# A change to a kernel

A Trainium2 kernel in raw Bass. Each change is traced through the code before it is run; then its result is given, and at the end why.

## The inputs

The reference program's inputs, by name, type and shape:

~~~text
x: float32 [625, 1024]
src: int32 [20000]
dst: int32 [20000]
edge_type_2: int32 [20000]
L0_gnn_ln_weight: float32 [1024]
L0_gnn_W_rel: float32 [2, 1024, 286]
L0_gnn_W_root: float32 [1024, 286]
L0_gnn_conv_bias: float32 [286]
L0_gnn_wo_weight: float32 [286, 1024]
L0_ffn_rW: float32 [1024, 8]
L0_ffn_rb: float32 [8]
L0_ffn_W1: float32 [8, 1024, 256]
L0_ffn_b1: float32 [8, 256]
L0_ffn_W2: float32 [8, 256, 1024]
L0_ffn_b2: float32 [8, 1024]
L0_ffn_sW1: float32 [2, 1024, 256]
L0_ffn_sb1: float32 [2, 256]
L0_ffn_sW2: float32 [2, 256, 1024]
L0_ffn_sb2: float32 [2, 1024]
~~~

## The kernel

This version passes the check below. Parts that the changes do not touch are left out, as marked.

~~~python
import concourse.bass as bass
from concourse import mybir
from contextlib import ExitStack
F32 = mybir.dt.float32
F32R = mybir.dt.float32r
F16 = mybir.dt.float16
I32 = mybir.dt.int32
U32 = mybir.dt.uint32
ALU = mybir.AluOpType
ACT = mybir.ActivationFunctionType
AX = mybir.AxisListType
class Tally:
    def __init__(self, sem):
        self.sem, self.n, self.off = sem, 0, 0
    def mark(self, ins):
        ins.then_inc(self.sem, 1)
        self.n += 1
        return self.n + self.off
    def now(self):
        return self.n + self.off
def window_regs(eng, win, NW, at, G):
    first = eng.value_load(win[0:1, bass.ds(at, 1)], min_val=0, max_val=G - 1)
    number = eng.value_load(win[0:1, bass.ds(NW + at, 1)], min_val=1, max_val=G)
    before = eng.value_load(win[0:1, bass.ds(2 * NW + at, 1)], min_val=0, max_val=NW * G)
    return first, number, before
def program(nc, x, src, dst, rel, ln_w, w_rel, w_root, conv_b, wo, rw, rb, w1, b1, w2, b2, sw1, sb1, sw2, sb2, out):
    N, D = x.shape
    E = src.shape[0]
    R, _, F = w_rel.shape
    NE, _, HID = w1.shape
    NS = sw1.shape[0]
    NX = NE + NS
    P = 128
    T = -(-N // P)
    rows = [min(P, N - t * P) for t in range(T)]
    KD = D // P
    KH = HID // P
    NP = 628
    NL = NP // 2
    CE = 125
    CG = 4
    EG = CG * CE
    G = E // EG
    assert G * EG == E
    KEYS = R * N
    WK = 126
    WD = WK // R
    NW = -(-KEYS // WK)
    ND = NW * WD
    assert NW * WK <= 2048
    NSRC = T * P
    FK = 96
    KF = -(-F // FK)
    frows = [min(FK, F - k * FK) for k in range(KF)]
    DH = D // 2
    ctx = ExitStack()
    with ctx:
        def sb(name, shape, dt=F32):
            return ctx.enter_context(nc.sbuf_tensor(name, shape, dt))
        def sem(name):
            return ctx.enter_context(nc.semaphore(name))
        xt = sb("xt", [P, 2, KD, NP], F32R)
        y_acc = sb("y_acc", [P, T, D])
        ident = sb("ident", [P, P])
        W_REL, W_ROOT, W_O = R * KD * F, KD * F, KF * D
        UNIT = KD * HID
# ... lines 67 to 69 left out
        def cut(n):
            nonlocal at
            at += n
            return arena_r[:, at - n:at]
        rel_hl = [cut(W_REL).rearrange("p (r k f) -> p r k f", r=R, k=KD) for _ in range(2)]
# ... lines 75 to 90 left out
        SLOT = KD * F
        raw = sb("raw", [P, 2 * SLOT])
        slot = [raw[:, i * SLOT:(i + 1) * SLOT] for i in range(2)]
        HF = F + 2
# ... lines 95 to 107 left out
        x3 = [work[:, i * D:(i + 1) * D] for i in range(2)]
# ... lines 109 to 119 left out
        rw_sb = sb("rw_sb", [P, KD, NE])
        rw_hl = sb("rw_hl", [P, KD, 2, NE], F32R)
        ident_r = sb("ident_r", [P, P], F32R)
# ... lines 123 to 156 left out
        ps = [ctx.enter_context(nc.psum_tensor(f"ps{i}", [P, 2, 512], F32)) for i in range(4)]
        def ps_rows(n):
            return ps[n % 2 if n < T else 1][:, :, :].rearrange("p a (b c) -> p (a b) c", c=P)
# ... lines 160 to 162 left out
        s_small = sem("s_small")
# ... lines 164 to 167 left out
        s_hi = sem("s_hi")
        s_lo = sem("s_lo")
# ... lines 170 to 193 left out
        s_h = sem("s_h")
        s_hs = sem("s_hs")
# ... lines 196 to 204 left out
        s_x3 = sem("s_xthree")
        s_rw = sem("s_rw")
        s_b1t = sem("s_b1t")
# ... lines 208 to 228 left out
        NG = 5
        NPAIR = NX // 2
        NRP = NE // 2
        def unit(pair, u):
            return NG + 4 * pair + u
        def w_slot(u):
            return (NG + u) % 2
        block = ctx.enter_context(nc.Block())
        @block.sync
        def _(sp):
            def load_x(t):
                sp.dma_start(y_acc[0:rows[t], t, :], x[t * P:t * P + rows[t], :]).then_inc(s_x[t], 16)
            def raw_free(n):
                if not isinstance(n, int) or n >= 2:
                    sp.wait_ge(s_lo, n - 1)
            load_x(0)
            load_x(1)
# ... lines 246 to 259 left out
            sp.dma_start(slot[0][0:frows[2], 0:D], wo[2 * FK:F, :]).then_inc(s_raw[0], 16)
            sp.dma_start(rw_sb[:, :, :], rw.rearrange("(k p) e -> p k e", p=P)).then_inc(s_small, 16)
            sp.dma_start(rb_row[:, :], rb.rearrange("(a n) -> a n", a=1).to_broadcast([P, NE])).then_inc(s_small, 16)
            sp.wait_ge(s_c, NW)
            sp.dma_start(b2_sb[0:NE, :], b2).then_inc(s_b2, 16)
            sp.dma_start(b2_sb[NE:NX, :], sb2).then_inc(s_b2, 16)
            def load_pair(w1s, w2s, pair):
                for u in range(4):
                    if isinstance(pair, int) and u < 2:
                        sp.wait_ge(*((s_slot1, 1) if w_slot(u) == 1 else (s_agg, T)))
                    raw_free(unit(pair, u))
                    s = w_slot(u)
                    if u < 2:
                        sp.dma_start(slot[s][:, 0:UNIT].rearrange("p (k n) -> p k n", k=KD),
                                     w1s(u)).then_inc(s_raw[s], 16)
                    else:
                        sp.dma_start(slot[s][:, 0:UNIT].rearrange("p (k n) -> p k n", k=KH),
                                     w2s(u - 2)).then_inc(s_raw[s], 16)
# ... lines 278 to 280 left out
            w2v = w2.rearrange("e (k p) n -> e p k n", p=P)
            with sp.Fori(0, NRP) as i:
                load_pair(lambda e: w1v[bass.ds(2 * i + e, 1)].rearrange("e p k n -> (e p) k n"),
                          lambda e: w2v[bass.ds(2 * i + e, 1)].rearrange("e p k n -> (e p) k n"), i + 1)
# ... lines 285 to 287 left out
            sp.wait_ge(s_out, 16 * T)
        N_CONST = 14
        def kf2(v, n):
            return v.rearrange("p (k n) -> p k n", k=n)
        gnn_units = [(kf2(slot[0], KD), rel_hl[0][:, 0], rel_hl[1][:, 0]),
                     (kf2(slot[1], KD), rel_hl[0][:, 1], rel_hl[1][:, 1]),
                     (kf2(slot[0], KD), root_hl[0], root_hl[1]),
                     (kf2(slot[1][0:FK, 0:2 * D], 2), wo_hl[0][0:FK, 0:2], wo_hl[1][0:FK, 0:2]),
                     (slot[0][0:frows[2], 0:D], wo_hl[0][0:frows[2], 2], wo_hl[1][0:frows[2], 2])]
        def group_of(first, j):
            return nc.s_assert_within(
                first + j, 0, G - 1, skip_runtime_bounds_check_because=
                "first + number is the end of the window's range, at most G whatever the keys are")
        @block.gpsimd
        def _(pool):
            k = Tally(s_const)
            k.mark(pool.memset(ident[:, :], 0.0))
            k.mark(pool.memset(tri[:, :], 0.0))
            k.mark(pool.iota(iota, [[1, NW * WK]], base=0, channel_multiplier=0,
# ... lines 307 to 329 left out
            def row_scale(t, n):
                r = rows[t]
                pool.wait_ge(s_mv, n + 1)
                own.mark(pool.tensor_scalar(rstd[0:r, t:t + 1], mv[0:r, t, 1:2], 1.0, 1e-5, ALU.mult, ALU.add))
                pool.wait_ge(s_p, own.n)
                own.mark(pool.tensor_tensor(rstd[0:r, t:t + 1], rstd[0:r, t:t + 1], minus_half[0:r, :], ALU.pow))
                pool.wait_ge(s_p, own.n)
                if n < T:
                    own.mark(pool.tensor_scalar(rstd_1[0:r, t:t + 1], rstd[0:r, t:t + 1], 1.0, 1.0,
                                                ALU.mult, ALU.add))
                pool.tensor_scalar(nmr[0:r, t:t + 1], mv[0:r, t, 0:1], rstd[0:r, t:t + 1], -1.0,
                                   ALU.mult, ALU.mult).then_inc(s_ln, 1)
            def unit_lo(n):
                raw_v, hi_v, lo_v = gnn_units[n]
                pool.wait_ge(s_hi, n + 1)
                pool.tensor_tensor(lo_v, raw_v, hi_v.bitcast(F32), ALU.subtract).then_inc(s_lo, 1)
            row_scale(0, 0)
            for t in range(T):
                r = rows[t]
                if t + 1 < T:
                    row_scale(t + 1, t + 1)
                pool.wait_ge(s_h0, t + 1)
                own.mark(pool.tensor_scalar(rms[0:r, t:t + 1], sumsq[0:r, t:t + 1], 1.0 / D, 1e-6,
                                            ALU.mult, ALU.add))
                pool.wait_ge(s_p, own.n)
                pool.tensor_tensor(rms[0:r, t:t + 1], rms[0:r, t:t + 1], minus_half[0:r, :],
                                   ALU.pow).then_inc(s_rms, 1)
                if t in (1, 2):
                    unit_lo(t - 1)
            for n in range(2, NG):
                unit_lo(n)
            pool.wait_ge(s_lo, NG)
            for t in range(T):
                pool.memset(h_rel[t][:, :, F:HF], 1.0).then_inc(s_ones, 1)
            for t in range(T):
                r = rows[t]
                pool.tensor_scalar(y_acc[0:r, t, :], y_acc[0:r, t, :], rstd_1[0:r, t:t + 1], nmr[0:r, t:t + 1],
                                   ALU.mult, ALU.add).then_inc(s_xh, 1)
            for t in range(T):
                row_scale(t, T + t)
        def unit_views(u):
            raw_v = slot[w_slot(u)][:, 0:UNIT]
            if u < 2:
                return [kf2(raw_v, KD)] + [w[:, u] for w in w1_hl]
            return [kf2(raw_v, KH)] + [w[:, u - 2] for w in w2_hl]
        def h_bank(t):
            return 3 - t % 2
        def projected(w):
            return (2 + w // R, w % R) if w < R * (T - 2) else (None, None)
        def agg_views(t):
            bank = ps[2 + t % 2][0:rows[t]]
            cut = 512 - (F + 1)
            return bank[:, 0, 0:F], [[(0, bank[:, 1, 0:F + 1])],
                                     [(0, bank[:, 1, F + 1:512]), (cut, bank[:, 0, F:2 * F + 1 - cut])]]
        def hidden_bank(pair, q):
            return ps[3 - q] if isinstance(pair, int) and pair == 0 and q < 2 else ps[q % 2]
        def wb_bank(e):
            return ps[(e + 1) % 2][:, :, :].rearrange("p a n -> p (a n)")
        def block_of(b):
            return b // 2, b % 2
        @block.scalar
        def _(act):
# ... lines 392 to 395 left out
            act.dma_start(b1_rows[NE * KH:NX * KH, :], sb1.rearrange("e (m p) -> (e m) p", p=P)).then_inc(s_b1, 16)
            def split_rows(t, n):
                act.wait_ge(s_xr, n + 1)
                act.activation(xt[:, 0, :, t * P:t * P + rows[t]],
                               ps_rows(n)[:, :, 0:rows[t]], ACT.Copy).then_inc(s_xhi, 1)
            def unit_hi(n):
                raw_v, hi_v, _ = gnn_units[n]
                act.wait_ge(s_raw[n % 2], 16 * (n // 2 + 1))
                act.activation(hi_v, raw_v, ACT.Copy).then_inc(s_hi, 1)
            def h_out(t):
                act.wait_ge(s_h, t + 1)
                act.wait_ge(s_lo, 3 if t < 2 else NG)
                act.activation(h_rel[t][0:rows[t], :, 0:F], ps[h_bank(t)][0:rows[t], :, 0:F], ACT.Copy).then_inc(s_hs, 1)
            for s in range(T + 1):
                if s < T:
                    t, r = s, rows[s]
                    act.wait_ge(s_ln, t + 1)
                    if t >= 2:
                        act.wait_ge(s_xr, t - 1)
                        act.wait_ge(s_n, t - 1)
                    v.mark(act.activation(h0[t % 2][0:r, :], y_acc[0:r, t, :], ACT.Identity,
                                          bias=nmr[0:r, t:t + 1], scale=rstd[0:r, t:t + 1]))
                    act.wait_ge(s_a, v.n)
                    act.activation(xn[t % 2][0:r, :], h0[t % 2][0:r, :], ACT.Square,
                                   accum_out=sumsq[0:r, t:t + 1]).then_inc(s_h0, 1)
                if s >= 1:
                    split_rows(s - 1, s - 1)
                if s in (1, 2, 4):
                    unit_hi(min(s - 1, 2))
                if s == 2:
                    act.wait_ge(s_bt, 1)
                    act.activation(b1_t[:, :], ps[2][:, 1, 0:NX * KH], ACT.Copy).then_inc(s_b1t, 1)
            h_out(0)
            unit_hi(3)
            h_out(1)
            unit_hi(4)
            act.wait_ge(s_small, 32)
            act.activation(rw_hl[:, :, 0, :], rw_sb[:, :, :], ACT.Copy).then_inc(s_rw, 1)
            act.activation(ident_r[:, :], ident[:, :], ACT.Copy).then_inc(s_b1t, 1)
            act.wait_ge(s_n, T)
            act.wait_ge(s_win, 2)
            def window_difs(w):
                first, number, before = window_regs(act, win, NW, w, G)
                with act.Fori(0, number) as j:
                    group = group_of(first, j)
                    for h in range(2):
                        act.wait_ge(s_eq[h], before + j + 1)
                        for c in (2 * h, 2 * h + 1):
                            ins = act.activation(key_dif[:, c, :], iota[0:CE, w * WK:(w + 1) * WK], ACT.Identity,
                                                 bias=key_t[:, c, bass.ds(group, 1)], scale=-1.0)
                        ins.then_inc(s_dif[h], 1)
            def window_out(w):
                u = w % 2
                act.wait_ge(s_c, w + 1)
                act.activation(a_t[:, 0:T - 1, :, w * WD:(w + 1) * WD],
                               ps[u][:, 0, 0:(T - 1) * WK].rearrange("p (s d r) -> p s r d", s=T - 1, r=R),
                               ACT.Copy)
                act.activation(a_t[:, T - 1, :, w * WD:(w + 1) * WD],
                               ps[u][:, 1, 0:WK].rearrange("p (d r) -> p r d", r=R), ACT.Copy).then_inc(s_at, 1)
                t, r = projected(w)
                if t is not None and r == R - 1:
                    h_out(t)
            for w in range(NW):
                window_difs(w)
                if w >= 1:
                    window_out(w - 1)
            window_out(NW - 1)
            def split_hi(pair, u):
                n = unit(pair, u)
                raw_v, hi_v, _ = unit_views(u)
                act.wait_ge(s_raw[w_slot(u)], 16 * ((n - w_slot(u)) // 2 + 1) if isinstance(pair, int)
                            else 16 * ((NG + u - w_slot(u)) // 2 + 1) + 32 * pair)
                if isinstance(pair, int) and pair == 0:
                    pass
                elif u < 2:
                    act.wait_ge(f_h, 2 * KH * pair)
                else:
                    act.wait_ge(f_y, 2 * T * pair)
                act.activation(hi_v, raw_v, ACT.Copy).then_inc(s_hi, 1)
            for s in range(T + 2):
                t = s - 2
                if 0 <= t < T:
                    r = rows[t]
                    act.wait_ge(s_ln, T + t + 1)
                    if t >= 2:
                        act.wait_ge(s_xr, T + t - 1)
                    act.activation(x3[t % 2][0:r, :], y_acc[0:r, t, :], ACT.Identity,
                                   bias=nmr[0:r, t:t + 1], scale=rstd[0:r, t:t + 1]).then_inc(s_x3, 1)
                t = s - 1
                if 0 <= t < T:
                    act.wait_ge(s_yt, t + 1)
                    if t >= 1:
                        act.wait_ge(s_o, t)
                    for k in range(KF):
                        ins = act.activation(yt_hl[0][0:frows[k], k, 0:rows[t]],
                                             ps[2 + t % 2][0:frows[k], 1, k * P:k * P + rows[t]], ACT.Copy)
                    ins.then_inc(s_yhi, 1)
                if s == T - 1:
                    split_hi(0, 0)
                if s < T:
                    r = rows[s]
                    act.wait_ge(s_m, s + 1)
                    act.activation(e_sb[0:r, :], m_sb[0:r, :], ACT.Exp).then_inc(s_e, 1)
                t = s - 2
                if 0 <= t < T:
                    split_rows(t, T + t)
            def hidden(pair, q, first_expert):
                hq = 2 * KH * pair + q
                act.wait_ge(f_h, hq + 1)
                act.wait_ge(f_lo, hq - 1) if not isinstance(hq, int) or hq >= 1 else None
                e = first_expert + q // KH
                col = b1_t[:, bass.ds(e * KH + q % KH, 1)] if not isinstance(e, int) else \
                    b1_t[:, e * KH + q % KH:e * KH + q % KH + 1]
                act.activation(g_sb[q % 2].rearrange("p (a n) -> p a n", a=2), hidden_bank(pair, q)[:, :, 0:NL],
                               ACT.Gelu, bias=col).then_inc(f_g, 1)
            def hidden_hi(pair, q):
                hq = 2 * KH * pair + q
                act.wait_ge(f_m, hq + 1)
                act.wait_ge(f_y, 2 * T * pair)
                act.activation(ht_hl[0][:, q, :], g_sb[q % 2], ACT.Copy).then_inc(f_hi, 1)
            def pair_act(pair, first_expert, last):
                if isinstance(pair, int) and pair == 0:
                    split_hi(0, 1)
                    act.wait_ge(s_gt, 1)
                    act.activation(g_t.rearrange("p (a n) -> p a n", a=2), ps[0][0:2 * NE, :, 0:NL],
                                   ACT.Copy).then_inc(s_gts, 1)
                split_hi(pair, 2)
                hidden(pair, 0, first_expert)
# ... lines 524 to 543 left out
            def wb_copy(e):
                act.wait_ge(s_wb, e + 1)
                act.activation(wb[:, e, 0:N + 1], wb_bank(e)[:, 0:N + 1], ACT.Copy).then_inc(s_wbs, 1)
            pair_act(0, NE, False)
            for e in range(6, NE):
# ... lines 549 to 553 left out
        def _(dve):
            v = Tally(s_v)
            def step(ins):
                v.mark(ins)
                dve.wait_ge(s_v, v.n)
# ... lines 559 to 566 left out
            def stats(t, n, ready, value):
                r = rows[t]
                dve.wait_ge(ready, value)
                for h in range(2):
                    v.mark(dve.bn_stats(st[0:r, h, :], y_acc[0:r, t, h * 512:(h + 1) * 512]))
                dve.wait_ge(s_v, v.n)
                dve.bn_aggr(mv[0:r, t, :], st[0:r, :, :]).then_inc(s_mv, 1)
                dve.wait_ge(s_mv, n + 1)
            def split_rows_lo(t, n):
                dve.wait_ge(s_xhi, n + 1)
                cols = slice(t * P, t * P + rows[t])
                dve.tensor_tensor(xt[:, 1, :, cols], ps_rows(n)[:, :, 0:rows[t]],
                                  xt[:, 0, :, cols].bitcast(F32), ALU.subtract).then_inc(s_xlo, 1)
            def ranges():
                dve.wait_ge(s_kt, 1)
                dve.tensor_copy(key_t, ps[2][0:CE, 0, 0:CG * G].rearrange("p (j g) -> p j g", j=CG))
                step(dve.tensor_copy(src_t, ps[2][0:CE, 0, CG * G:2 * CG * G].rearrange("p (j g) -> p j g", j=CG)))
                kmin, kmax = ps[3][0:NW, 0, 0:G], ps[3][0:NW, 0, G:2 * G]
                step(dve.tensor_scalar(act_a, kmax, first_key[:, :], None, ALU.is_ge))
                step(dve.scalar_tensor_tensor(act_a, kmin, last_key[:, :], act_a, ALU.is_le, ALU.mult))
                step(dve.tensor_tensor(act_b, act_a, down, ALU.mult))
                step(dve.tensor_tensor(act_a, act_a, up, ALU.mult))
                step(dve.tensor_reduce(rng[:, 0:1], act_b, AX.X, ALU.max))
                step(dve.tensor_reduce(rng[:, 1:2], act_a, AX.X, ALU.max))
                step(dve.tensor_scalar(rng[:, 2:3], rng[:, 0:1], -1.0, float(G), ALU.mult, ALU.add))
                step(dve.tensor_scalar(rng[:, 2:3], rng[:, 2:3], float(G - 1), None, ALU.min))
                step(dve.tensor_tensor(rng[:, 3:4], rng[:, 1:2], rng[:, 2:3], ALU.subtract))
                dve.tensor_scalar(rng[:, 3:4], rng[:, 3:4], 1.0, None, ALU.max).then_inc(s_rng, 1)
            for s in range(T + 2):
                if s < T:
                    stats(s, s, s_x[s], 16)
                t = s - 1
                if 0 <= t < T:
                    r = rows[t]
                    dve.wait_ge(s_rms, t + 1)
                    if t == 0:
                        dve.wait_ge(s_lnw, 32)
                    dve.scalar_tensor_tensor(xn[t % 2][0:r, :], h0[t % 2][0:r, :], rms[0:r, t:t + 1],
                                             lnw_row[0:r, :], ALU.mult, ALU.mult).then_inc(s_n, 1)
                t = s - 2
                if 0 <= t < T:
                    split_rows_lo(t, t)
                if s == 0:
                    ranges()
# ... lines 611 to 629 left out
            for w in range(NW):
                window_hots(w)
            dve.wait_ge(s_rw, 1)
            dve.tensor_tensor(rw_hl[:, :, 1, :], rw_sb[:, :, :], rw_hl[:, :, 0, :].bitcast(F32),
                              ALU.subtract).then_inc(s_rw, 1)
            def split_lo(pair, u):
                raw_v, hi_v, lo_v = unit_views(u)
                dve.wait_ge(s_hi, unit(pair, u) + 1)
                dve.tensor_tensor(lo_v, raw_v, hi_v.bitcast(F32), ALU.subtract).then_inc(s_lo, 1)
            for s in range(T + 2):
                t = s - 1
                if 0 <= t < T:
                    dve.wait_ge(s_yhi, t + 1)
                    for k in range(KF):
                        f, r = frows[k], rows[t]
                        ins = dve.tensor_tensor(yt_hl[1][0:f, k, 0:r], ps[2 + t % 2][0:f, 1, k * P:k * P + r],
                                                yt_hl[0][0:f, k, 0:r].bitcast(F32), ALU.subtract)
                    ins.then_inc(s_ylo, 1)
                if s == T - 1:
                    split_lo(0, 0)
                if s < T:
                    r = rows[s]
                    dve.wait_ge(s_agg, s + 1)
                    if s >= 1:
                        dve.wait_ge(s_yt, s)
                    root_o, agg_o = agg_views(s)
                    for k in range(R):
                        v.mark(dve.tensor_scalar(cnt[0:r, k:k + 1], agg_o[k][-1][1][:, -1:], 1.0, None, ALU.max))
                    step(dve.tensor_tensor(z_sb[0:r, :], root_o, bias_row[0:r, :], ALU.add))
                    step(dve.reciprocal(inv[0:r, :], cnt[0:r, :]))
                    for k in range(R):
                        for at, o in agg_o[k]:
                            n = min(at + o.shape[1], F) - at
                            v.mark(dve.scalar_tensor_tensor(z_sb[0:r, at:at + n], o[:, 0:n], inv[0:r, k:k + 1],
                                                            z_sb[0:r, at:at + n], ALU.mult, ALU.add))
                        dve.wait_ge(s_v, v.n)
                    dve.tensor_scalar(m_sb[0:r, :], z_sb[0:r, :], 0.0, None, ALU.min).then_inc(s_m, 1)
                    step(dve.tensor_scalar(z_sb[0:r, :], z_sb[0:r, :], 0.0, None, ALU.max))
                    dve.wait_ge(s_e, s + 1)
                    dve.scalar_tensor_tensor(z_sb[0:r, :], e_sb[0:r, :], -1.0, z_sb[0:r, :],
                                             ALU.add, ALU.add).then_inc(s_y, 1)
                t = s - 1
                if 0 <= t < T:
                    r = rows[t]
                    dve.wait_ge(s_o, t + 1)
                    dve.wait_ge(s_xh, t + 1)
                    dve.tensor_tensor(y_acc[0:r, t, :], y_acc[0:r, t, :],
                                      ps[0][0:r, :, :].rearrange("p a n -> p (a n)"), ALU.add).then_inc(s_x2, 1)
                    stats(t, T + t, s_x2, t + 1)
                t = s - 2
                if 0 <= t < T:
                    split_rows_lo(t, T + t)
            def route():
                dve.wait_ge(s_g, 1)
                for n in range(2):
                    for t in range(T):
                        r, c = rows[t], (2 * t + n) * NE
                        other = rb_row[0:r, :] if n == 0 else gate[0:r, t, :]
                        v.mark(dve.tensor_tensor(gate[0:r, t, :], ps[1][0:r, 0, c:c + NE], other, ALU.add))
                    dve.wait_ge(s_v, v.n)
                for t in range(T):
                    v.mark(dve.max(top[:, t, :], gate[:, t, :]))
                dve.wait_ge(s_v, v.n)
                for t in range(T):
                    v.mark(dve.max_index(top_i[:, t, :], top[:, t, :], gate[:, t, :]))
                dve.wait_ge(s_v, v.n)
                step(dve.tensor_tensor(gd[:, :], top[:, :, 1], top[:, :, 0], ALU.subtract))
                dve.tensor_copy(top_f[:, :, :], top_i[:, :, 0:2]).then_inc(s_gd, 1)
                dve.wait_ge(s_ge, 1)
                step(dve.tensor_scalar(gs[:, :], ge[:, :], 1.0, None, ALU.add))
                step(dve.reciprocal(pr[:, 0, :], gs[:, :]))
                step(dve.tensor_tensor(pr[:, 1, :], pr[:, 0, :], ge[:, :], ALU.mult))
                ei = e_idx[:, :].rearrange("p (a e) -> p a e", a=1).to_broadcast([P, T, NE])
                for j in range(2):
                    tf = top_f[:, :, j:j + 1].to_broadcast([P, T, NE])
                    pj = pr[:, j, :].rearrange("p (t a) -> p t a", a=1).to_broadcast([P, T, NE])
                    step(dve.tensor_tensor(hot[:, j], tf, ei, ALU.is_equal))
                    step(dve.tensor_tensor(hot[:, j], hot[:, j], pj, ALU.mult))
                step(dve.memset(w_sb[:, :, NE:NX], 1.0 / NS))
                dve.tensor_tensor(w_sb[:, :, 0:NE], hot[:, 0], hot[:, 1], ALU.add).then_inc(s_w, 1)
                dve.wait_ge(s_w, 1)
                step(dve.tensor_copy(w_hl[:, 0], w_sb[:, :, :]))
                dve.tensor_tensor(w_hl[:, 1], w_sb[:, :, :], w_hl[:, 0].bitcast(F32), ALU.subtract).then_inc(s_wr, 1)
            def hidden_scale(pair, q, e):
                hq = 2 * KH * pair + q
                dve.wait_ge(f_g, hq + 1)
                if e is None:
                    dve.tensor_scalar(g_sb[q % 2], g_sb[q % 2], 1.0 / NS, None, ALU.mult).then_inc(f_m, 1)
                else:
                    row = wb[:, bass.ds(e + q // KH, 1), :].rearrange("p a n -> p (a n)") \
                        if not isinstance(e, int) else wb[:, e + q // KH, :]
                    dve.tensor_tensor(g_sb[q % 2], g_sb[q % 2], row, ALU.mult).then_inc(f_m, 1)
            def hidden_lo(pair, q):
                hq = 2 * KH * pair + q
                dve.wait_ge(f_hi, hq + 1)
                dve.tensor_tensor(ht_hl[1][:, q, :], g_sb[q % 2], ht_hl[0][:, q, :].bitcast(F32),
                                  ALU.subtract).then_inc(f_lo, 1)
            def add_block(pair, b):
                t, h = block_of(b)
                n = 2 * T * pair + b
                dve.wait_ge(f_y, n + 1)
                dve.wait_ge(f_acc, n - 2 * T + 1) if not isinstance(pair, int) or pair > 0 else None
                dve.tensor_tensor(y_acc[0:rows[t], t, h * DH:(h + 1) * DH], y_acc[0:rows[t], t, h * DH:(h + 1) * DH],
                                  ps[2 + b % 4 // 2][0:rows[t], b % 2, :], ALU.add).then_inc(f_acc, 1)
            def pair_dve(pair, e, last):
                split_lo(pair, 2)
                for q in range(2):
                    hidden_scale(pair, q, e)
                for q in range(2):
                    hidden_lo(pair, q)
                split_lo(pair, 3)
                if e is None:
                    route()
                for q in range(2, 4):
                    hidden_scale(pair, q, e)
                for q in range(2, 4):
                    hidden_lo(pair, q)
                if e is None:
                    dve.wait_ge(s_wt, 1)
                    dve.tensor_copy(w_t[:, 0:N], ps[0][0:NX, :, :].rearrange("p a n -> p (a n)")[:, 0:N]) \
                       .then_inc(s_wts, 1)
                for b in range(2 * T):
                    add_block(pair, b)
                    if not last and b in (1, 4):
                        split_lo(pair + 1, b // 3)
            step(dve.memset(wb[:, :, N + 1:NP], 0.0))
            split_lo(0, 1)
            pair_dve(0, None, False)
            dve.wait_ge(s_wbs, NE)
            with dve.Fori(0, NRP - 1) as i:
                pair_dve(i + 1, 2 * i, False)
            pair_dve(NRP, 2 * NRP - 2, True)
        @block.tensor
        def _(pe):
            def hilo(out_ap, parts, start=True, stop=True):
                n = 3 * len(parts)
                k = 0
                for (lh, ll), (rh, rl) in parts:
                    for a, b in ((lh, rh), (lh, rl), (ll, rh)):
                        ins = pe.matmul(out_ap, a, b, start=start and k == 0, stop=stop and k == n - 1)
                        k += 1
                return ins
# ... lines 772 to 783 left out
            pe.wait_ge(s_b1, 32)
            pe.transpose(ps[2][:, 1, 0:NX * KH], b1_rows[:, :], ident[0:NX * KH, 0:NX * KH]).then_inc(s_bt, 1)
            def rows_t(source, ready, t, n):
                pe.wait_ge(ready, t + 1)
                if n >= 2:
                    pe.wait_ge(s_xlo, n - 1 if n < T else n)
                for k in range(KD):
                    ins = pe.transpose(ps_rows(n)[:, k, 0:rows[t]], source[t % 2][0:rows[t], k * P:(k + 1) * P],
                                       ident[0:rows[t], 0:rows[t]])
                ins.then_inc(s_xr, 1)
# ... lines 794 to 798 left out
            pe.matmul(ps[3][0:1, 1, 2 * NW:3 * NW], rng[:, 3:4], tri[:, :], start=True, stop=True).then_inc(s_rt, 1)
            def project(t, r):
                cols = slice(t * P, t * P + rows[t])
                return hilo(ps[h_bank(t)][0:rows[t], r, 0:F],
                            [((xt[:, 0, k, cols], xt[:, 1, k, cols]), (rel_hl[0][:, r, k], rel_hl[1][:, r, k]))
                             for k in range(KD)])
            for t in range(2, T):
                rows_t(xn, s_n, t, t)
                if t < 4:
                    pe.wait_ge(s_xlo, t - 1)
                    if t == 2:
                        pe.wait_ge(s_win, 1)
                        pe.wait_ge(s_lo, R)
                    else:
                        pe.wait_ge(s_b1t, 1)
                    for r in range(R):
                        ins = project(t - 2, r)
                    ins.then_inc(s_h, 1)
            pe.wait_ge(s_xlo, T)
            def window_counts(w):
                first, number, before = window_regs(pe, win, NW, w, G)
                u = w % 2
                if w >= 2:
                    pe.wait_ge(s_at, w - 1)
                full, last = ps[u][:, 0, 0:(T - 1) * WK], ps[u][:, 1, 0:WK]
                for o in (full, last):
                    pe.matmul(o, zeros[:, 0:P], zeros[:, 0:o.shape[1]], start=True, stop=False)
                with pe.Fori(0, number) as j:
                    for h in range(2):
                        pe.wait_ge(s_hot[h], before + j + 1)
                        for c in (2 * h, 2 * h + 1):
                            for s in range(T):
                                o = full[:, s * WK:(s + 1) * WK] if s < T - 1 else last
                                ins = pe.matmul(o, src_hot[c][:, s * P:(s + 1) * P], key_hot[:, c, :],
                                                start=False, stop=False)
                        ins.then_inc(s_used[h], 1)
                for o in (full, last):
                    ins = pe.matmul(o, zeros[:, 0:P], zeros[:, 0:o.shape[1]], start=False, stop=True)
                ins.then_inc(s_c, 1)
            for w in range(NW):
                window_counts(w)
                t, r = projected(w)
                if t is not None:
                    if t >= 2:
                        pe.wait_ge(s_hs, t - 1)
                    ins = project(t, r)
                    if r == R - 1:
                        ins.then_inc(s_h, 1)
            def root(t, whole=True):
                if t >= 2:
                    pe.wait_ge(s_ylo, t - 1)
                cols = slice(t * P, t * P + rows[t])
                hilo(agg_views(t)[0], [((xt[:, 0, k, cols], xt[:, 1, k, cols]), (root_hl[0][:, k], root_hl[1][:, k]))
                                       for k in range(KD)], start=whole, stop=whole)
            def aggregate(t, r, tiles, start=True, stop=True):
                cols = slice(t * P, t * P + rows[t])
                for at, o in agg_views(t)[1][r]:
                    for s in tiles:
                        ins = pe.matmul(o, a_t[0:rows[s], s, r, cols], h_rel[s][0:rows[s], r, at:at + o.shape[1]],
                                        start=start and s == tiles[0], stop=stop and s == tiles[-1])
                return ins
            def elu_t(t):
                pe.wait_ge(s_y, t + 1)
                for k in range(KF):
                    ins = pe.transpose(ps[2 + t % 2][0:frows[k], 1, k * P:k * P + rows[t]],
                                       z_sb[0:rows[t], k * FK:k * FK + frows[k]], ident[0:rows[t], 0:rows[t]])
                ins.then_inc(s_yt, 1)
            def output(t):
                pe.wait_ge(s_ylo, t + 1)
                if t >= 1:
                    pe.wait_ge(s_x2, t)
                for h in range(2):
                    ins = hilo(ps[0][0:rows[t], h, :],
                               [((yt_hl[0][0:frows[k], k, 0:rows[t]], yt_hl[1][0:frows[k], k, 0:rows[t]]),
                                 (wo_hl[0][0:frows[k], k, h * DH:(h + 1) * DH],
                                  wo_hl[1][0:frows[k], k, h * DH:(h + 1) * DH])) for k in range(KF)])
                ins.then_inc(s_o, 1)
            def gates(a):
                for k in range(KD):
                    for n in range(2):
                        ins = pe.matmul(ps[0][0:2 * NE, a, 0:NL], rw_hl[:, k, :, :].rearrange("p a e -> p (a e)"),
                                        xt[:, n, k, a * NL:(a + 1) * NL],
                                        start=(k == 0 and n == 0), stop=(k == KD - 1 and n == 1))
                return ins
            def up_half(pair, e, m, a):
                return hilo(hidden_bank(pair, KH * e + m)[:, a, 0:NL],
                            [((w1_hl[0][:, e, k, m * P:(m + 1) * P], w1_hl[1][:, e, k, m * P:(m + 1) * P]),
                              (xt[:, 0, k, a * NL:(a + 1) * NL], xt[:, 1, k, a * NL:(a + 1) * NL]))
                             for k in range(KD)])
            pe.wait_ge(s_lo, NG)
            pe.wait_ge(s_at, NW)
            pe.wait_ge(s_hs, T)
            pe.wait_ge(s_ones, T)
            slot0, slot1 = (0, 1, 2), (3, 4)
            for s in range(T - 1):
                root(s)
                aggregate(s, 0, slot0 + slot1)
                if s >= 1:
                    elu_t(s - 1)
                aggregate(s, 1, slot0 + slot1).then_inc(s_agg, 1)
                if s >= 1:
                    output(s - 1)
                if s >= 2:
                    rows_t(x3, s_x3, s - 2, T + s - 2)
            pe.wait_ge(s_ylo, T - 2)
            banks = [ps[2 + (T - 1) % 2][0:rows[-1], a, :] for a in range(2)]
            for bank in banks:
                pe.matmul(bank, zeros[:, 0:rows[-1]], zeros[:, :], start=True, stop=False)
            for r in range(R):
                ins = aggregate(T - 1, r, slot1, start=False, stop=False)
            ins.then_inc(s_slot1, 1)
            root(T - 1, whole=False)
            aggregate(T - 1, 0, slot0, start=False, stop=False)
            elu_t(T - 2)
            aggregate(T - 1, 1, slot0, start=False, stop=False)
            for bank in banks:
                ins = pe.matmul(bank, zeros[:, 0:rows[-1]], zeros[:, :], start=False, stop=True)
            ins.then_inc(s_agg, 1)
            output(T - 2)
            rows_t(x3, s_x3, T - 3, 2 * T - 3)
            assert NL <= (T - 2) * P
            pe.wait_ge(s_xlo, 2 * T - 2)
            pe.wait_ge(s_lo, unit(0, 0) + 1)
            up_half(0, 0, 0, 0)
            elu_t(T - 1)
            rows_t(x3, s_x3, T - 2, 2 * T - 2)
            output(T - 1)
            up_half(0, 0, 1, 0)
            pe.wait_ge(s_rw, 2)
            pe.wait_ge(s_x2, T)
            gates(0)
            rows_t(x3, s_x3, T - 1, 2 * T - 1)
            pe.wait_ge(s_xlo, 2 * T)
            gates(1).then_inc(s_gt, 1)
# ... lines 933 to 939 left out
            def up_expert(pair, e):
                pe.wait_ge(s_lo, unit(pair, e) + 1)
                for m in range(KH):
                    q = KH * e + m
                    hq = 2 * KH * pair + q
                    if not isinstance(pair, int):
                        pe.wait_ge(f_g, hq - 1)
                    elif m == 1:
                        pe.wait_ge(s_gd, 1)
                    for a in range(2):
                        ins = up_half(pair, e, m, a)
                    ins.then_inc(f_h, 1)
            def down_pair(pair, bias):
                def part(b, experts, start, stop):
                    t, h = block_of(b)
                    cols = slice(t * P, t * P + rows[t])
                    return hilo(ps[2 + b % 4 // 2][0:rows[t], b % 2, :],
                                [((ht_hl[0][:, KH * e + m, cols], ht_hl[1][:, KH * e + m, cols]),
                                  (w2_hl[0][:, e, m, h * DH:(h + 1) * DH], w2_hl[1][:, e, m, h * DH:(h + 1) * DH]))
                                 for e in experts for m in range(KH)], start=start, stop=stop)
                def opened(b):
                    n = 2 * T * pair + b
                    if not isinstance(n, int) or n >= 4:
                        pe.wait_ge(f_acc, n - 1 if b < 2 else n - 3)
                    return True
                pe.wait_ge(s_lo, unit(pair, 2) + 1)
                pe.wait_ge(f_lo, 2 * KH * pair + KH)
                if bias:
# ... lines 968 to 970 left out
                if bias:
# ... lines 972 to 977 left out
                    ins.then_inc(s_wt, 1)
                pe.wait_ge(s_lo, unit(pair, 3) + 1)
                pe.wait_ge(f_lo, 2 * KH * pair + 2 * KH)
                for b in range(2 * T):
# ... lines 982 to 992 left out
            def spread(e):
                if e == 0:
                    pe.wait_ge(s_wr, 1)
                    pe.wait_ge(s_b1t, 2)
                if e >= 2:
                    pe.wait_ge(s_wbs, e - 1)
# ... lines 999 to 1005 left out
            def pair_pe(pair):
                up_expert(pair, 0)
                up_expert(pair, 1)
                down_pair(pair, False)
# ... lines 1010 to 1015 left out
INS = ["x", "src", "dst", "edge_type_2", "L0_gnn_ln_weight", "L0_gnn_W_rel", "L0_gnn_W_root", "L0_gnn_conv_bias",
       "L0_gnn_wo_weight", "L0_ffn_rW", "L0_ffn_rb", "L0_ffn_W1", "L0_ffn_b1", "L0_ffn_W2", "L0_ffn_b2",
       "L0_ffn_sW1", "L0_ffn_sb1", "L0_ffn_sW2", "L0_ffn_sb2"]
def kernel(**inputs):
# ... lines 1020 to 1024 left out
    for name in INS:
        a = np.ascontiguousarray(inputs[name])
        arrays[f"in_{name}"] = a
        args.append(nc.dram_tensor(f"in_{name}", a.shape, mybir.dt.from_np(a.dtype), kind="ExternalInput").ap())
    out = nc.dram_tensor("out", inputs["x"].shape, F32, kind="ExternalOutput").ap()
# ... lines 1030 to 1032 left out
~~~

## The check

Each version is built for the chip and then run in the instruction-level simulator with its race detector on. The run must end, and the outputs must be finite and agree with the reference within bounds. A version can fail by a data race, a semaphore race, a deadlock, NaN or inf, wrong values, a read of memory that it has not written, or a refusal by the build. The simulator fills memory that was never written with NaN and refuses most reads of bytes that still belong to an earlier tile.

## Change 1, to the kernel above

~~~diff
--- before.py
+++ after.py
@@ -294,6 +294,10 @@
                      (kf2(slot[0], KD), root_hl[0], root_hl[1]),
                      (kf2(slot[1][0:FK, 0:2 * D], 2), wo_hl[0][0:FK, 0:2], wo_hl[1][0:FK, 0:2]),
                      (slot[0][0:frows[2], 0:D], wo_hl[0][0:frows[2], 2], wo_hl[1][0:frows[2], 2])]
+        def unit_lo(eng, n):
+            raw_v, hi_v, lo_v = gnn_units[n]
+            eng.wait_ge(s_hi, n + 1)
+            eng.tensor_tensor(lo_v, raw_v, hi_v.bitcast(F32), ALU.subtract).then_inc(s_lo, 1)
         def group_of(first, j):
             return nc.s_assert_within(
                 first + j, 0, G - 1, skip_runtime_bounds_check_because=
@@ -339,10 +343,6 @@
                                                 ALU.mult, ALU.add))
                 pool.tensor_scalar(nmr[0:r, t:t + 1], mv[0:r, t, 0:1], rstd[0:r, t:t + 1], -1.0,
                                    ALU.mult, ALU.mult).then_inc(s_ln, 1)
-            def unit_lo(n):
-                raw_v, hi_v, lo_v = gnn_units[n]
-                pool.wait_ge(s_hi, n + 1)
-                pool.tensor_tensor(lo_v, raw_v, hi_v.bitcast(F32), ALU.subtract).then_inc(s_lo, 1)
             row_scale(0, 0)
             for t in range(T):
                 r = rows[t]
@@ -354,10 +354,9 @@
                 pool.wait_ge(s_p, own.n)
                 pool.tensor_tensor(rms[0:r, t:t + 1], rms[0:r, t:t + 1], minus_half[0:r, :],
                                    ALU.pow).then_inc(s_rms, 1)
-                if t in (1, 2):
-                    unit_lo(t - 1)
+            pool.wait_ge(s_lo, 2)
             for n in range(2, NG):
-                unit_lo(n)
+                unit_lo(pool, n)
             pool.wait_ge(s_lo, NG)
             for t in range(T):
                 pool.memset(h_rel[t][:, :, F:HF], 1.0).then_inc(s_ones, 1)
@@ -418,20 +417,15 @@
                     act.wait_ge(s_a, v.n)
                     act.activation(xn[t % 2][0:r, :], h0[t % 2][0:r, :], ACT.Square,
                                    accum_out=sumsq[0:r, t:t + 1]).then_inc(s_h0, 1)
+                if s == 1:
+                    unit_hi(0)
                 if s >= 1:
                     split_rows(s - 1, s - 1)
-                if s in (1, 2, 4):
-                    unit_hi(min(s - 1, 2))
+                if s in (1, 4):
+                    unit_hi(1 + s // 4)
                 if s == 2:
                     act.wait_ge(s_bt, 1)
                     act.activation(b1_t[:, :], ps[2][:, 1, 0:NX * KH], ACT.Copy).then_inc(s_b1t, 1)
-            h_out(0)
-            unit_hi(3)
-            h_out(1)
-            unit_hi(4)
-            act.wait_ge(s_small, 32)
-            act.activation(rw_hl[:, :, 0, :], rw_sb[:, :, :], ACT.Copy).then_inc(s_rw, 1)
-            act.activation(ident_r[:, :], ident[:, :], ACT.Copy).then_inc(s_b1t, 1)
             act.wait_ge(s_n, T)
             act.wait_ge(s_win, 2)
             def window_difs(w):
@@ -457,7 +451,15 @@
                     h_out(t)
             for w in range(NW):
                 window_difs(w)
-                if w >= 1:
+                if w == 0:
+                    h_out(0)
+                    h_out(1)
+                    unit_hi(3)
+                    unit_hi(4)
+                    act.wait_ge(s_small, 32)
+                    act.activation(rw_hl[:, :, 0, :], rw_sb[:, :, :], ACT.Copy).then_inc(s_rw, 1)
+                    act.activation(ident_r[:, :], ident[:, :], ACT.Copy).then_inc(s_b1t, 1)
+                else:
                     window_out(w - 1)
             window_out(NW - 1)
             def split_hi(pair, u):
@@ -490,15 +492,15 @@
                         ins = act.activation(yt_hl[0][0:frows[k], k, 0:rows[t]],
                                              ps[2 + t % 2][0:frows[k], 1, k * P:k * P + rows[t]], ACT.Copy)
                     ins.then_inc(s_yhi, 1)
+                t = s - 2
+                if 0 <= t < T:
+                    split_rows(t, T + t)
                 if s == T - 1:
                     split_hi(0, 0)
                 if s < T:
                     r = rows[s]
                     act.wait_ge(s_m, s + 1)
                     act.activation(e_sb[0:r, :], m_sb[0:r, :], ACT.Exp).then_inc(s_e, 1)
-                t = s - 2
-                if 0 <= t < T:
-                    split_rows(t, T + t)
             def hidden(pair, q, first_expert):
                 hq = 2 * KH * pair + q
                 act.wait_ge(f_h, hq + 1)
@@ -595,6 +597,8 @@
             for s in range(T + 2):
                 if s < T:
                     stats(s, s, s_x[s], 16)
+                if s in (3, 4):
+                    unit_lo(dve, s - 3)
                 t = s - 1
                 if 0 <= t < T:
                     r = rows[t]
@@ -645,6 +649,9 @@
                         ins = dve.tensor_tensor(yt_hl[1][0:f, k, 0:r], ps[2 + t % 2][0:f, 1, k * P:k * P + r],
                                                 yt_hl[0][0:f, k, 0:r].bitcast(F32), ALU.subtract)
                     ins.then_inc(s_ylo, 1)
+                t = s - 2
+                if 0 <= t < T:
+                    split_rows_lo(t, T + t)
                 if s == T - 1:
                     split_lo(0, 0)
                 if s < T:
@@ -676,9 +683,6 @@
                     dve.tensor_tensor(y_acc[0:r, t, :], y_acc[0:r, t, :],
                                       ps[0][0:r, :, :].rearrange("p a n -> p (a n)"), ALU.add).then_inc(s_x2, 1)
                     stats(t, T + t, s_x2, t + 1)
-                t = s - 2
-                if 0 <= t < T:
-                    split_rows_lo(t, T + t)
             def route():
                 dve.wait_ge(s_g, 1)
                 for n in range(2):
@@ -737,9 +741,9 @@
                     hidden_scale(pair, q, e)
                 for q in range(2):
                     hidden_lo(pair, q)
-                split_lo(pair, 3)
                 if e is None:
                     route()
+                split_lo(pair, 3)
                 for q in range(2, 4):
                     hidden_scale(pair, q, e)
                 for q in range(2, 4):
@@ -815,6 +819,18 @@
                         ins = project(t - 2, r)
                     ins.then_inc(s_h, 1)
             pe.wait_ge(s_xlo, T)
+            def h_half(w, half):
+                t, r = projected(w)
+                if t is None:
+                    return
+                if half == 0 and t >= 2:
+                    pe.wait_ge(s_hs, t - 1)
+                cols = slice(t * P, t * P + rows[t])
+                ins = hilo(ps[h_bank(t)][0:rows[t], r, 0:F],
+                           [((xt[:, 0, k, cols], xt[:, 1, k, cols]), (rel_hl[0][:, r, k], rel_hl[1][:, r, k]))
+                            for k in range(half * KD // 2, (half + 1) * KD // 2)], start=half == 0, stop=half == 1)
+                if half == 1 and r == R - 1:
+                    ins.then_inc(s_h, 1)
             def window_counts(w):
                 first, number, before = window_regs(pe, win, NW, w, G)
                 u = w % 2
@@ -823,7 +839,7 @@
                 full, last = ps[u][:, 0, 0:(T - 1) * WK], ps[u][:, 1, 0:WK]
                 for o in (full, last):
                     pe.matmul(o, zeros[:, 0:P], zeros[:, 0:o.shape[1]], start=True, stop=False)
-                with pe.Fori(0, number) as j:
+                def group(j):
                     for h in range(2):
                         pe.wait_ge(s_hot[h], before + j + 1)
                         for c in (2 * h, 2 * h + 1):
@@ -832,18 +848,16 @@
                                 ins = pe.matmul(o, src_hot[c][:, s * P:(s + 1) * P], key_hot[:, c, :],
                                                 start=False, stop=False)
                         ins.then_inc(s_used[h], 1)
+                group(0)
+                h_half(w, 0)
+                with pe.Fori(1, number) as j:
+                    group(j)
                 for o in (full, last):
                     ins = pe.matmul(o, zeros[:, 0:P], zeros[:, 0:o.shape[1]], start=False, stop=True)
                 ins.then_inc(s_c, 1)
             for w in range(NW):
                 window_counts(w)
-                t, r = projected(w)
-                if t is not None:
-                    if t >= 2:
-                        pe.wait_ge(s_hs, t - 1)
-                    ins = project(t, r)
-                    if r == R - 1:
-                        ins.then_inc(s_h, 1)
+                h_half(w, 1)
             def root(t, whole=True):
                 if t >= 2:
                     pe.wait_ge(s_ylo, t - 1)
@@ -895,11 +909,11 @@
                 aggregate(s, 0, slot0 + slot1)
                 if s >= 1:
                     elu_t(s - 1)
+                if s >= 2:
+                    rows_t(x3, s_x3, s - 2, T + s - 2)
                 aggregate(s, 1, slot0 + slot1).then_inc(s_agg, 1)
                 if s >= 1:
                     output(s - 1)
-                if s >= 2:
-                    rows_t(x3, s_x3, s - 2, T + s - 2)
             pe.wait_ge(s_ylo, T - 2)
             banks = [ps[2 + (T - 1) % 2][0:rows[-1], a, :] for a in range(2)]
             for bank in banks:
@@ -910,12 +924,12 @@
             root(T - 1, whole=False)
             aggregate(T - 1, 0, slot0, start=False, stop=False)
             elu_t(T - 2)
+            rows_t(x3, s_x3, T - 3, 2 * T - 3)
             aggregate(T - 1, 1, slot0, start=False, stop=False)
             for bank in banks:
                 ins = pe.matmul(bank, zeros[:, 0:rows[-1]], zeros[:, :], start=False, stop=True)
             ins.then_inc(s_agg, 1)
             output(T - 2)
-            rows_t(x3, s_x3, T - 3, 2 * T - 3)
             assert NL <= (T - 2) * P
             pe.wait_ge(s_xlo, 2 * T - 2)
             pe.wait_ge(s_lo, unit(0, 0) + 1)
~~~

### Trace

1. Hunks in the diff's order.
 - `unit_lo` gains an engine argument. Units 0 and 1 go from Pool to DVE at `s in (3, 4)`, and Pool gains `wait_ge(s_lo, 2)`. Touched: `rel_hl[1]`, `s_hi`, `s_lo`.
 - ACT: `unit_hi(0)` goes before `split_rows(0)`, `unit_hi(1)` to s=1, `unit_hi(2)` stays at s=4.
 - ACT: `h_out(0)`, `h_out(1)`, `unit_hi(3)`, `unit_hi(4)`, `rw_hl` and `ident_r` move behind `window_difs(0)`.
 - ACT: the second-phase `split_rows` goes before `split_hi` and Exp. DVE: `split_rows_lo` moves up likewise.
 - DVE: `route()` goes before `split_lo(pair, 3)`.
 - PE: `project` for windows becomes `h_half`, half after group 0 and half after the window. Group 0 is peeled off the Fori.
 - PE: `rows_t(x3, ...)` goes before `aggregate(s, 1)`, and likewise in the tail.

2. Count of `s_lo`. DVE issues units 0 and 1 in order, values 1 and 2. Pool waits 2 and then adds 3, 4, 5. Could increments of two engines meet one wait? `pool.wait_ge(s_lo, 2)` orders them. `raw_free(2)` waits 1, which is unit 0 read, and `raw_free(3)` waits 2. PE's `pe.wait_ge(s_lo, R)` needs both relation units, as R=2 (two `gnn_units` relations). Each value keeps its meaning.

3. First-phase cycles, with T=5 from `slot0, slot1 = (0, 1, 2), (3, 4)`. DVE s=3 does stats(3), then needs `s_hi` 1, given at ACT s=1 from a load with no prior user. ACT s=4 `unit_hi(2)` needs the second load of slot 0, so `s_lo` 1, so DVE s=3. DVE s=3 needs ACT only up to `split_rows(1)` at s=2 and rms(2), which follows ACT s=2. PE at t=2 waits `s_lo` 2, from DVE s=4 straight after stats(4). Before it DVE needs transposes only of tiles 0 and 1, which PE issued earlier. No cycle here.

4. The DVE subtract reads `raw_v` and `hi_v.bitcast(F32)` in SBUF and writes `lo_v`; `split_lo` uses the same operand kinds on this engine. All are full 128-partition views starting at partition 0, so the two inputs start in one quadrant, as the Trainium skill's VectorE page asks. Legal.

5. Split projection. w=0: `projected(0)` = (2, 0), bank `ps[3]` row 0, since `h_bank(2)` = 3. Half 0 covers the lower half of k with start, half 1 the upper half with stop. Between them PE writes only `ps[w % 2]`, that is ps[0] or ps[1]. Does a start clear a half-finished sum? The Trainium skill's PSUM page limits a first matmul's clearing to its own 2 KiB bank and quadrants; r selects a separate bank and nothing else starts there. w=5 gives (4, 1), the last; w=6 returns `(None, None)`. The sum is complete.

6. Peeled group. `group(0)` waits `before + 0 + 1`, and Fori(1, number) waits from `before + 2`. `number` has `min_val=1`, so there is always a group 0 to peel. `s_used` still rises once per half per group where `number` is at least 2.

7. Moved `h_out(0)`: can the wait close a cycle? PE at w=0 does group 0, then `h_half(0, 0)` executes `pe.wait_ge(s_hs, t - 1)` = 1. That comes from `h_out(0)`, now after all of `window_difs(0)`. ACT there waits `s_eq[h] >= before + j + 1` for every j below `number`. `key_hot[:, c, :]` and `src_hot[c]` carry no j index, so DVE must have `s_used` from group j-1 before refilling a half. With PE parked, groups 0 and 1 can be made; group 2 needs `s_used` from group 1, which PE gives only past the wait.

8. The effect of step 7 depends on where `s_eq` is incremented, in `window_hots`, which is left out. If `s_eq` rises after the refill, with one initial count, ACT gets through three groups; if it rises at the refill itself, two. `number` is data: keys ordered by destination spread a window over few groups, while unordered keys make it G. The input values are not printed. With few groups ACT leaves the loop, `h_out(0)` finds `s_h` 1 and `s_lo` 3, and PE resumes. This remains an open hazard.

9. Later windows. w=2 needs `s_hs` 2, from `h_out(1)` right after window 0's difs. w=4 needs 3, from `window_out(1)`, issued after `window_difs(2)`; that needs `s_c` 2 and `s_h` 3, given by PE before w=2. w=4 therefore waits only on work two windows back.

10. Delayed `unit_hi(3)` and `unit_hi(4)`. `h_out(2)` waits `s_lo` NG=5; Pool's units 3 and 4 need `s_hi` 4 and 5, both issued by ACT before `window_out(0)`. `h_out(1)` now precedes `unit_hi(3)`, but its own `s_lo` 3 wait is unchanged and never covered unit 3's Pool read, so the swap takes away no ordering.

11. Second phase, s=2: PE does aggregate(2,0), elu_t(1), rows_t(0). The last needs `s_x3` 1, following output(0) at s=1 through DVE add, stats, Pool and ACT. ACT does yhi(1) and split_rows(0); DVE does ylo(1) and split_rows_lo(0), then waits `s_agg` 3, which PE issues with no new wait. Transposes go to ps[1], the open aggregate is in ps[2], output in ps[0]: separate banks. s=3: rows_t(1) waits `s_xlo` 6, and DVE's split of tile 0 came at s=2.

12. Tail. rows_t(2) at n=7 waits `s_xlo` 7 and `s_x3` 3, from output(2), issued at s=3. ACT then does yhi(3), split_rows(2), Exp; DVE does ylo(3), split_rows_lo(2), giving `s_xlo` 8 = 2T-2 for `up_half`. Final rows_t(3) and rows_t(4) keep their places. `xt` columns of tile t are overwritten only after transposes that PE issued behind root(t), with `s_xr` between them.

13. `route()` before `split_lo(0, 3)`: `s_lo` 9 comes later. The printed PE wait for it is `unit(pair, 3) + 1`, behind the bias part. The `s_g` and `s_ge` producers are partly left out, but no printed line makes them wait for `s_lo` 9, and of other engines `route` itself waits only on those two.

14. Weighing. The only hazard left is step 7: a hang if window 0 spans more groups than the one-deep halves allow. The run-time ranges in `ranges` suggest ordered edges with short windows, where ACT gets through. Everything else closes by a named wait. The forecast leans towards a pass, with the `s_hs` wait inside `window_counts(0)` the riskiest access, closed for short windows by `h_out(0)` after `window_difs(0)`; deadlock is the alternative.

Verdict before the run: it passes the check (chance of passing: 60 in 100).

### Result

The version deadlocked.

~~~text
DeadlockException: Deadlock detected!
simulate(): machine quiescent with 41 timeline(s) still parked — deadlock:
  core 0 I-1421: parked on SemWait { wait: SyncWait { sync_type: semaphore, id: 134, ant_name: Some("s_used0"), wait_mode: sem_ge_reg, wait_value: None, wait_reg: Some("DVE_tmp_1418") }, receive_overhead_ns: 11 }
  core 0 I-213: parked on SemWait { wait: SyncWait { sync_type: semaphore, id: 113, ant_name: Some("s_hi"), wait_mode: sem_ge_imm, wait_value: Some(4), wait_reg: None }, receive_overhead_ns: 35 }
  core 0 I-2812: parked on SemWait { wait: SyncWait { sync_type: semaphore, id: 144, ant_name: Some("s_hs"), wait_mode: sem_ge_imm, wait_value: Some(1), wait_reg: None }, receive_overhead_ns: 29 }
[cut]
~~~

## Trying a fix

Step 7 found it: `s_hs` parked at 1 is `h_half(0, 0)`'s wait, `s_used0` is DVE starved of PE's later groups, and `s_hi` parked at 4 is Pool's unit 3 behind the same `window_difs(0)`. Window 0's first half must follow its group loop; the list is cut.

~~~diff
--- before.py
+++ after.py
@@ -850,7 +850,10 @@
                         ins.then_inc(s_used[h], 1)
                 group(0)
-                h_half(w, 0)
+                if w > 0:
+                    h_half(w, 0)
                 with pe.Fori(1, number) as j:
                     group(j)
+                if w == 0:
+                    h_half(w, 0)
                 for o in (full, last):
                     ins = pe.matmul(o, zeros[:, 0:P], zeros[:, 0:o.shape[1]], start=False, stop=True)
~~~

PE now serves every group of window 0 before it asks for `s_hs` 1, so ACT can leave `window_difs(0)` and reach `h_out(0)`. Windows 2 and 4 ask for `s_hs` 2 and 3, which ACT gives without needing their own later groups. Both halves of each sum keep their order, and no count changes. The remaining risk is a later fault that the deadlock hid, most likely in the second phase's reordering or in `route()` beside left-out waits. Chance of passing: 85 in 100.

The patched version passed the check.

The run confirms that the deadlock is gone and that no second fault fails the check; the patched version was not run on a chip. The patch cures the fault. It gives up one overlap: the first half of window 0's projection no longer stands between `group(0)` and the later groups. Windows 1 to 5 keep theirs. Issuing `h_out(0)` before `window_difs(0)` is another place to mend, at the price of that move. That DVE needs `s_used` before it refills a half rests on `window_hots`, which is left out; the parked `s_used0` wait and the pass of the patched version agree with it.

## Why change 1 failed

The deciding rule comes from the code: each engine's waits stand in program order, so a wait whose increment stands behind another engine's loop must not come before the work that this loop needs. Before the change, `h_out(0)` stood ahead of `window_difs(0)`, and PE projected only after the window's Fori. A chip would hang too on the same data, since the Trainium skill's hang page lists unsatisfiable semaphore waits as a cause; not run.

The trace in hindsight. Step 7 derived this cycle correctly. Its count of the group where DVE stops is not confirmed by the message, because the `s_used0` wait holds its value in a register and `window_hots` is not printed. Step 8 named both cases, few groups for ordered keys and G for unordered ones, and rightly left the hazard open. No printed line sorts the edges. The printed code admits the long case: `number` is loaded with `max_val=G`, and the `s_assert_within` reason says "at most G whatever the keys are". In unordered edges nearly every group can span window 0's keys, so `number` can come near G.

The false step is 14: it took the windows to be short enough for ACT to get through, and so forecast a pass. A wait that must be met for every `number` from 1 to G was judged only for small ones.

Step 9's counts for windows 2 and 4 hold. The trace claimed no second fault, and the patched version's pass showed none.

To carry over. When a wait is moved into or ahead of a loop that feeds another engine, check that its increment does not stand behind iterations of that engine's loop that need the work after the wait, and test it at the largest trip count the code admits, not at a count assumed from the data.
